# A change to a kernel

A Trainium2 kernel in raw Bass. Each change is traced through the code before it is run; then its result is given, and at the end why.

## The inputs

The reference program's inputs, by name, type and shape:

~~~text
L0_attn_x: float32 [4, 1024, 256]
L0_attn_qkv_w: float32 [256, 768]
L0_attn_qkv_b: float32 [768]
L0_attn_gate_w: float32 [256, 256]
L0_attn_gate_b: float32 [256]
L0_attn_ln_g: float32 [256]
L0_attn_ln_b: float32 [256]
L0_ffn_w_q: float32 [256, 512]
L0_ffn_w_k: float32 [256, 512]
L0_ffn_w_gate: float32 [256, 64]
L0_ffn_value_experts: float32 [8, 8, 256, 64]
L0_ffn_output_experts: float32 [8, 8, 64, 256]
L1_attn_Wq: float32 [256, 256]
L1_attn_bq: float32 [256]
L1_attn_Wk: float32 [256, 256]
L1_attn_bk: float32 [256]
L1_attn_Wv: float32 [256, 256]
L1_attn_bv: float32 [256]
L1_attn_Wo: float32 [256, 256]
L1_attn_bo: float32 [256]
L1_attn_dp_w1: float32 [256, 128]
L1_attn_dp_b1: float32 [128]
L1_attn_ln_g: float32 [128]
L1_attn_ln_b: float32 [128]
L1_attn_dp_w2: float32 [128, 1]
L1_attn_dp_b2: float32 [1]
L1_attn_g_w1: float32 [1, 16]
L1_attn_g_b1: float32 [16]
L1_attn_g_w2: float32 [16, 1]
L1_attn_g_b2: float32 [1]
L1_ffn_w1_w: float32 [1024, 256]
L1_ffn_w1_s: float32 [1024]
L1_ffn_w2_w: float32 [1024, 256]
L1_ffn_w2_s: float32 [1024]
L1_ffn_h1_w: float32 [1024, 1024]
L1_ffn_h1_s: float32 [1024]
L1_ffn_h2_w: float32 [1024, 1024]
L1_ffn_h2_s: float32 [1024]
L1_ffn_w3_w: float32 [256, 1024]
L1_ffn_w3_s: float32 [256]
~~~

## The kernel

This version passes the check below. Parts that the changes do not touch are left out, as marked.

~~~python
from collections import namedtuple
from contextlib import ExitStack
import numpy as np
import concourse.bass as bass
from concourse import mybir
ALU = mybir.AluOpType
ACT = mybir.ActivationFunctionType
F32 = mybir.dt.float32
F32R = mybir.dt.float32r
BF16 = mybir.dt.bfloat16
AX_X = mybir.AxisListType.X
P = 128
D = 256
KC = D // P
SEQS = 4
T = 1024
NT = T // P
HALF = 512
NH = T // HALF
# ... lines 20 to 23 left out
H1, DH1 = 16, 16
# ... lines 25 to 31 left out
        def sb(name, shape, dt=F32):
            return ctx.enter_context(nc.sbuf_tensor("sb_" + name, shape, dt))
        self.ps = ctx.enter_context(nc.psum_tensor("sums", [P, 8 * HALF], F32))
# ... lines 35 to 43 left out
def bank(ps, n, lo=0, hi=HALF, rows=slice(0, P)):
    return ps[rows, n * HALF + lo:n * HALF + hi]
def halves(lo, hi):
    return [(max(lo, h * HALF), min(hi, (h + 1) * HALF)) for h in range(NH) if max(lo, h * HALF) < min(hi, (h + 1) * HALF)]
class Chain:
    def __init__(self, engine, sem):
        self.engine, self.sem, self.n = engine, sem, 0
    def __call__(self, instruction):
        self.n += 1
        instruction.then_inc(self.sem, 1)
        self.engine.wait_ge(self.sem, self.n)
# ... lines 55 to 73 left out
        last = dve.bn_stats(m.stats[:, t, :], m.nx[:, t, :])
# ... lines 75 to 77 left out
        last = dve.bn_aggr(m.moments[:, t, :], m.stats[:, t, :])
# ... lines 79 to 144 left out
def entry_copy(act, m, s, xT, affine=None):
# ... lines 146 to 164 left out
def layer1(nc, ctx, held, m, I, src, dst, former):
    sb = lambda name, shape, dt=F32: ctx.enter_context(nc.sbuf_tensor("l1_" + name, shape, dt))
    wqkv, wgate = sb("wqkv", [P, KC, 3 * D]), sb("wgate", [P, KC, D])
    bqkv, bgate, hbgate = sb("bqkv", [P, 6]), sb("bgate", [P, KC]), sb("hbgate", [P, KC])
    bv, lng, lnb = sb("bv", [P, D]), sb("lng", [P, KC]), sb("lnb", [P, KC])
    qT, kT = sb("qT", [P, KC, T]), sb("kT", [P, KC, T])
    v = sb("v", [P, NT, D + 2])
    gate = sb("gate", [P, 2 * NH, HALF])
# ... lines 173 to 176 left out
    xT, y = sb("xT", [P, KC, T]), m.x
    ld = signals(nc, held, "l1_load", "consts made masks weights ones hb")
# ... lines 179 to 372 left out
def layer2(nc, ctx, held, m, I, src, dst, former):
    sb = lambda name, shape, dt=F32: ctx.enter_context(nc.sbuf_tensor("l2_" + name, shape, dt))
# ... lines 375 to 377 left out
    xT = sb("xT", [P, KC, T])
    vx = sb("vx", [P, NT, H0 // 2, 3 * DH0])
# ... lines 380 to 385 left out
    RK, RT = 4, 4
# ... lines 387 to 412 left out
    MASKS, AHEAD = 3, 3
# ... lines 414 to 421 left out
    ld = signals(nc, held, "l2_load", "gate_in ve_in rest_in cleared ones sel")
# ... lines 423 to 450 left out
        step = Chain(dve, s4.chain)
# ... lines 452 to 484 left out
        for _ in range(times):
# ... lines 486 to 508 left out
    PROJ = 7
# ... lines 510 to 514 left out
        for kc in range(KC):
# ... lines 516 to 518 left out
    def hi_parts(act, c, j):
        kind, n = parts[j]
        cols = slice(n * HALF, (n + 1) * HALF)
        act.wait_ge(s2.qk_mm, 4 * c + j + 1)
# ... lines 523 to 544 left out
    def values(b):
# ... lines 546 to 555 left out
        with nc.Block() as block:
            @block.sync
            def _(sp):
                if b == 0:
                    for tile, name in ((wg, "wg2"), (prio, "prio")):
                        sp.dma_start(tile[:], I[name]).then_inc(ld.gate_in, 16)
# ... lines 562 to 569 left out
            def _(pe):
# ... lines 571 to 578 left out
                if b == 0:
                    for t in range(NT):
                        entry_turn(pe, t, TURN_BANKS)
                    pe.wait_ge(ld.gate_in, 32)
# ... lines 583 to 608 left out
            def _(act):
                def expert_hi(h):
# ... lines 611 to 613 left out
                    act.copy(vhi[:, h % 2, :, :], ve[:, h % 2, :, :]).then_inc(s.ve_hi, 1)
                def take_gates(n):
                    act.wait_ge(s.gates_turned, n + 1)
                    act.copy(gmT[:, n * HALF:(n + 1) * HALF], bank(m.ps, PROJ)).then_inc(s.gmT_ready, 1)
# ... lines 618 to 635 left out
            def _(dve):
                tiles = lambda x: x.rearrange("p (t n) -> p t n", t=NT)
                if b == 0:
                    for t in range(NT):
                        x_lo(dve, t)
                    dve.wait_ge(ld.gate_in, 32)
# ... lines 642 to 644 left out
                for n, (h, t) in enumerate(order):
# ... lines 646 to 650 left out
                    dve.tensor_tensor(by_key(vm[:, n % VM, :]), by_key(bank(m.ps, n % RING)),
                                      gm[:, at:at + NE].unsqueeze(1).to_broadcast([P, DH0, NE]), ALU.mult).then_inc(s.value_masked, 1)
                    if not pooled(n):
                        dve.wait_ge(s.value_masked, n + 1)
                        dve.tensor_reduce(vx[:, t, h // 2, vin(h)], by_key(vm[:, n % VM, :]), AX_X, ALU.add).then_inc(s.v_ready, 1)
# ... lines 656 to 664 left out
            def _(pool):
# ... lines 666 to 672 left out
                if b == 0:
# ... lines 674 to 676 left out
                    pool.memset(vx[:, :, :, DH0:2 * DH0], 1.0).then_inc(ld.ones, 1)
# ... lines 678 to 681 left out
                for n, (h, t) in enumerate(order):
# ... lines 683 to 690 left out
                    if pooled(n):
# ... lines 692 to 695 left out
                        pool.tensor_tensor(vx[:, t, h // 2, vin(h)], slot[:, :, 0], slot[:, :, 1], ALU.add).then_inc(s.pool_v_ready, 1)
    def attention(own, b):
        sb = lambda name, shape, dt=F32: own.enter_context(nc.sbuf_tensor(f"l2b_{name}_{b}", shape, dt))
# ... lines 699 to 703 left out
        through = lambda k: sum(kk <= k for kk, _lo, _hi in units)
# ... lines 705 to 726 left out
        with nc.Block() as block:
            @block.sync
            def _(sp):
# ... lines 730 to 737 left out
                for h in range(H0):
                    if h >= 2:
                        sp.wait_ge(carried[h % 2], carried_to(h - 2))
                    if h >= RK:
                        sp.wait_ge(s.score_mm, U * (h - RK + 1))
                    for k in range(NT):
                        t = NT - 1 - k
                        sp.wait_ge(s.max_read, NT * h + k + 1)
# ... lines 746 to 751 left out
                        if over >= 0 and k == ROW_OUT:
                            sp.wait_ge(s.o_read, over + 1)
# ... lines 754 to 757 left out
                        if over >= 0 and k == SPREAD:
# ... lines 759 to 761 left out
                            sp.dma_start(rden[vcol(over), :], inverse[over:over + 1, :].to_broadcast([DH0, T])).then_inc(s.rden_in, 16)
                sp.wait_ge(s.oe_in, 16)
            @block.tensor
            def _(pe):
                def maxima(h, k):
                    t = NT - 1 - k
                    if k == 0:
                        pe.wait_ge(s.qk_parts, 4 * (h // 2) + 2)
                        pe.wait_ge(s.qk_hi, 4 * (h // 2) + 3)
                    if k == NT // 2:
                        pe.wait_ge(s.qk_hi, 4 * (h // 2) + 4)
                    if h and k <= NT // 2:
                        pe.wait_ge(s.max_read, NT * h + k)
                    elif k >= 2:
                        pe.wait_ge(s.max_read, NT * h + k - 1)
                    for lo, hi in halves(0, (t + 1) * P):
                        pe.matmul(bank(m.ps, max_bank(h, k), lo, hi), qst[:, h % RK, t * P:(t + 1) * P], kst[:, h % RK, lo:hi],
                                  start=True, stop=True)
                    pe.matmul(bank(m.ps, max_bank(h, k), t * P, (t + 1) * P), m.ident16[:, :], m.mask_qk[:, :],
                              start=False, stop=True, skip_group_check=True).then_inc(s.max_mm, 1)
                def scores(h, k):
                    for n, (kk, lo, hi) in enumerate(units, U * h):
# ... lines 784 to 789 left out
                        if n >= 3:
                            pe.wait_ge(s.exp_ready, n - 2)
# ... lines 792 to 795 left out
                        pe.matmul(out, krow[0:ROWS, h % RK, at], qrow[0:ROWS, h % RK, lo:hi], start=False,
                                  stop=True).then_inc(s.score_mm, 1)
                def weighted(h, k):
                    pe.wait_ge(s.exp_ready, U * h + through(k))
                    if k == 0 and h:
                        pe.wait_ge(s.o_read, h)
                    for lo, hi in halves(k * P, T):
                        last = pe.matmul(bank(m.ps, PV, lo, hi), vx[:, k, h // 2, DH0 * (h % 2):DH0 * (h % 2) + P], prob[:, k % 2, lo:hi], start=(k == 0),
                                         stop=True, skip_group_check=True)
                    last.then_inc(s.pv_mm, 1)
                for x in ticks:
# ... lines 807 to 812 left out
                    if has(h1):
                        maxima(h1, k1)
                        if h1 == 0:
                            warm(pe, PROJ, 1)
# ... lines 817 to 819 left out
                    if x in MASK_AT:
                        pe.wait_ge(s.max_read, NT * H0)
                        mask(pe, MASK_AT[x])
            @block.scalar
            def _(act):
                def exps(h, k):
                    for n, (kk, lo, hi) in enumerate(units, U * h):
                        if kk != k:
                            continue
                        act.wait_ge(s.score_mm, n + 1)
                        if NT * h + k >= 2:
                            act.wait_ge(s.pv_mm, NT * h + k - 1)
                        act.activation(prob[:, k % 2, lo:hi], bank(m.ps, n % 3, 0, hi - lo), ACT.Exp,
                                       scale=SCALE0).then_inc(s.exp_ready, 1)
                def head_out(h):
                    act.wait_ge(s.pv_mm, NT * (h + 1))
                    if h >= 2:
                        act.wait_ge(s.o_ready, h - 1)
                    act.copy(od[:, h % 2, :], bank(m.ps, PV, 0, T)).then_inc(s.o_read, 1)
                for x in ticks:
# ... lines 840 to 846 left out
                    if x in SPLIT_HI:
                        es = slice(SPLIT_HI[x] * EH, (SPLIT_HI[x] + 1) * EH)
                        act.wait_ge(s.oe_in, 16)
                        act.copy(ohi0[:, es, :], oe[:, es, :]).then_inc(s3.oe_hi, 1)
# ... lines 851 to 854 left out
            def _(dve):
                for x in ticks:
                    h1, k1 = peaked_in(x)
                    if has(h1):
                        t = NT - 1 - k1
                        dve.wait_ge(s.max_mm, NT * h1 + k1 + 1)
                        dve.reduce_max(mx[:, h1, t:t + 1], bank(m.ps, max_bank(h1, k1), 0, (t + 1) * P), AX_X).then_inc(s.max_read, 1)
# ... lines 862 to 870 left out
                    if x in SPLIT_LO:
                        es = slice(SPLIT_LO[x] * EH, (SPLIT_LO[x] + 1) * EH)
                        dve.wait_ge(s3.oe_hi, SPLIT_LO[x] + 1)
                        dve.wait_ge(s.score_mm, U * (H0 - 2))
# ... lines 875 to 879 left out
            def _(pool):
# ... lines 881 to 886 left out
                step = Chain(pool, s.weight_chain)
# ... lines 888 to 897 left out
                for h in range(DIVIDED):
# ... lines 899 to 902 left out
                    pool.tensor_tensor(oT[vcol(h), h // 2, :], od[vcol(h), h % 2, :], rden[vcol(h), :], ALU.mult).then_inc(s.o_ready, 1)
                pool.wait_ge(s.o_ready, DIVIDED)
                for i in range(AHEAD):
                    route_lo(pool, i)
    def output_experts(own, b):
        sb = lambda name, shape, dt=F32: own.enter_context(nc.sbuf_tensor(f"l2c_{name}_{b}", shape, dt))
# ... lines 909 to 928 left out
        with nc.Block() as block:
            @block.sync
            def _(sp):
# ... lines 932 to 940 left out
                for h in (6, 7):
                    sp.dma_start(rden[vcol(h), :], inverse[h:h + 1, :].to_broadcast([DH0, T])).then_inc(s.last_rden_in, 16)
# ... lines 943 to 955 left out
            def _(pool):
                clear(pool, s2)
                for i in range(AHEAD, len(blocks)):
                    route_lo(pool, i)
            @block.scalar
            def _(act):
                def expert_hi(c, j):
# ... lines 963 to 966 left out
                    act.copy(ohi_of(c, es), oe[:, es, :]).then_inc(s.oe_hi, 1)
                for i in range(AHEAD, len(blocks)):
# ... lines 969 to 983 left out
            def _(dve):
# ... lines 985 to 991 left out
                for i in range(AHEAD, len(blocks)):
# ... lines 993 to 1018 left out
                    if i in last_o_at:
# ... lines 1020 to 1022 left out
                        dve.tensor_tensor(oT[vcol(h), h // 2, cols], od[vcol(h), h % 2, cols], rden[vcol(h), cols],
                                          ALU.mult).then_inc(s.last_o_ready, 1)
# ... lines 1025 to 1030 left out
                for t in range(NT):
                    dve.wait_ge(s.out_mm, len(blocks) - (t < NT // 2))
                    dve.tensor_tensor(m.x[:, t, :], m.x[:, t, :], m.ps[:, t * D:(t + 1) * D], ALU.add).then_inc(s.y_ready, 1)
            @block.tensor
            def _(pe):
                for i in range(AHEAD, len(blocks) + AHEAD):
# ... lines 1037 to 1039 left out
                    k = i - AHEAD
                    c, e, n = blocks[k]
                    if k == 1:
                        pe.wait_ge(s.routed, AHEAD)
# ... lines 1044 to 1055 left out
                    if i == LOGITS_AT:
                        gate_logits(pe)
    for b in range(SEQS):
        values(b)
        with ExitStack() as own:
            attention(own, b)
# ... lines 1062 to 1070 stand in the diff
    GROUPS = H1 // G1
    R = 4 * DH1
    HPC = P // R
    QC = H1 // HPC
    HF = 128
    GF = 16
    wq, wk, wv, wo = sb("wq", [P, KC, D]), sb("wk", [P, KC, D]), sb("wv", [P, KC, D]), sb("wo", [P, KC, D])
    bq, bk, bv, bo = sb("bq", [P, KC]), sb("bk", [P, KC]), sb("bv", [P, D]), sb("bo", [P, D])
    w1 = sb("w1", [P, KC, HF])
    hv = sb("hv", [P, 4, HF])
    gv = sb("gv", [P, 3, GF])
    b2 = sb("b2", [P, 2])
    select = sb("select", [P, 2, 2, 4, P], F32R)
    krow = sb("krow", [P, 1])
    rowpick = sb("rowpick", [P, 2, P], BF16)
# ... lines 1086 to 1091 stand in the diff
    s1 = signals(nc, held, "l3_proj", PROJ3)
    s2 = signals(nc, held, "l3_attn", ATTN3)
    s3 = signals(nc, held, "l3_out", OUT3)
# ... lines 1095 to 1108 stand in the diff
        items = [(c, n, kind) for c in range(KC) for n in range(NH) for kind in (0, 1)]
        VECTOR_FROM = 3
# ... lines 1111 to 1117 stand in the diff
            at, first = 2 * (j % 2), 4 * c + 2 * (j % 2)
            return (m.ps[:, at * HALF:(at + 2) * HALF].rearrange("p (a n) -> p a n", a=2),
                    (kst if kind else qst)[:, first:first + 2, n * HALF:(n + 1) * HALF])
        s = s1
        with nc.Block() as block:
            @block.sync
            def _(sp):
                if b == 0:
                    for signal, pairs in ((ld.hidden_in, ((w1, "w13"), (hv, "hv3"))),
                                          (ld.proj_in, ((wq, "wq3"), (bq, "bq3"), (wk, "wk3"), (bk, "bk3"))),
                                          (ld.select_in, ((given, "select3"), (krow, "krow3"))),
                                          (ld.value_in, ((wv, "wv3"), (bv, "bv3"))),
                                          (ld.drift_in, ((gv, "gv3"), (b2, "b23"))),
                                          (ld.mask_in, ((given_pick, "rowpick3"), (given_mask, "rowmask3"))),
                                          (ld.out_in, ((wo, "wo3"), (bo, "bo3")))):
                        for tile, name in pairs:
                            sp.dma_start(tile[:], I[name]).then_inc(signal, 16)
                    sp.wait_ge(ld.out_in, 32)
            @block.tensor
            def _(pe):
                entry_transpose(pe, m, s)
                for t in range(NT):
                    pe.wait_ge(s.xT_ready, t + 1)
                    if b == t == 0:
                        pe.wait_ge(ld.hidden_in, 32)
                    for c in range(KC):
                        last = pe.matmul(bank(m.ps, HIDDEN, t * HF, (t + 1) * HF), xT[:, c, t * P:(t + 1) * P], w1[:, c, :],
                                         start=(c == 0), stop=(c == KC - 1))
                    last.then_inc(s.h_mm, 1)
                def project(i):
                    c, n, kind = items[i]
                    if i >= 2:
                        pe.wait_ge(s.z_ready, i - 1)
                    for kc in range(KC):
                        last = pe.matmul(bank(m.ps, PROJ + i % 2), (wk if kind else wq)[:, kc, c * P:(c + 1) * P],
                                         xT[:, kc, n * HALF:(n + 1) * HALF], start=(kc == 0), stop=(kc == KC - 1))
                    last.then_inc(s.qk_mm, 1)
                if b == 0:
                    pe.wait_ge(ld.proj_in, 64)
                for i in range(2):
# ... lines 1158 to 1164 stand in the diff
                    pe.wait_ge(s.lo_ready, i + 1)
                    for j in (2 * i, 2 * i + 1):
                        if j >= 2:
                            k = j - 2
                            pe.wait_ge(s.dve_stacked if by_vector(k) else s.act_stacked,
                                       vectors_to(k) if by_vector(k) else scalars_to(k))
                        for a in range(2):
                            r = 2 * (j % 2) + a
# ... lines 1173 to 1187 stand in the diff
            def _(act):
                entry_copy(act, m, s, xT)
                if b == 0:
                    act.wait_ge(ld.proj_in, 64)
                    act.wait_ge(ld.select_in, 32)
                    act.copy(select[:, :, :, :, :].rearrange("p a b r n -> p (a b r n)"), given[:, :]).then_inc(ld.select, 1)
                act.wait_ge(s.var_ready, NT)
                act.activation(sd[:, :], mom[:, :, 1], ACT.Sqrt, bias=m.eps[:, 0:1]).then_inc(s.sd_ready, 1)
                def split(i):
                    c, n, kind = items[i]
                    act.wait_ge(s.qk_mm, i + 1)
                    if i >= RZ:
                        act.wait_ge(s.stack_mm, 2 * (i - RZ + 1))
                    for out in (zhi, z):
                        last = act.activation(out[:, i % RZ, :], bank(m.ps, PROJ + i % 2), ACT.Identity,
                                              bias=(bk if kind else bq)[:, c:c + 1])
                    last.then_inc(s.z_ready, 1)
                for i in range(2):
                    split(i)
                for i in range(len(items)):
                    if i + 2 < len(items):
                        split(i + 2)
                    for j in (2 * i, 2 * i + 1):
                        if not by_vector(j):
                            act.wait_ge(s.stack_mm, j + 1)
                            got, to = spread(j)
                            if items[i][2]:
                                act.activation(to, got, ACT.Identity, bias=krow[:, 0:1]).then_inc(s.act_stacked, 1)
                            else:
                                act.copy(to, got).then_inc(s.act_stacked, 1)
                    if i == GELU_AFTER:
                        act.wait_ge(s.hn_ready, 1)
                        act.activation(h[:, :, :], h[:, :, :], ACT.Gelu).then_inc(s.gelu_ready, 1)
                    if i == G_GELU_AFTER:
                        act.wait_ge(s.g_ready, 1)
                        act.activation(g[:, :, :], g[:, :, :], ACT.Gelu).then_inc(s.g_gelu, 1)
                    if i == TANH_AFTER:
                        act.wait_ge(s.gate_in, 1)
                        act.activation(gate[:, :], drift[:, :], ACT.Tanh, bias=b2[:, 1:2]).then_inc(s.gate_ready, 1)
                if b == 0:
                    act.wait_ge(ld.mask_in, 32)
                    for to, given_part in ((rowpick, given_pick[:, :, :]), (rowmask_qk, given_mask[:, 0, :, :]),
                                           (rowmask_kq, given_mask[:, 1, :, :])):
                        act.copy(to[:, :, :], given_part).then_inc(ld.masks, 1)
            @block.gpsimd
            def _(pool):
                clear(pool, s3)
                clear(pool, sf)
                if b == 0:
                    pool.memset(vx[:, :, :, DH1:], 1.0).then_inc(ld.ones, 1)
                for i in range(len(items)):
                    pool.wait_ge(s.z_ready, i + 1)
                    pool.tensor_tensor(zlo[:, i % RZ, :], z[:, i % RZ, :], zhi[:, i % RZ, :].bitcast(F32),
                                       ALU.subtract).then_inc(s.lo_ready, 1)
# ... lines 1242 to 1247 left out
            def _(dve):
                step = Chain(dve, s.chain)
                over_t = lambda row, w: row.unsqueeze(1).to_broadcast([P, NT, w])
                over_f = lambda col, w: col.unsqueeze(2).to_broadcast([P, NT, w])
                def stack(i):
                    j = 2 * i + 1
                    dve.wait_ge(s.stack_mm, j + 1)
                    got, to = spread(j)
                    if items[i][2]:
# ... lines 1257 to 1271 stand in the diff
                                       over_t(hv[:, 0, :], HF), ALU.add))
                for t in range(NT):
                    last = dve.bn_stats(hst[:, t, :], h[:, t, :])
                step(last)
                for t in range(NT):
                    dve.bn_aggr(mom[:, t, :], hst[:, t, :]).then_inc(s.var_ready, 1)
                dve.wait_ge(s.sd_ready, 1)
                inverse_sd(step, dve, m, r[:, :], mom[:, :, 1], sd[:, :])
                step(dve.tensor_tensor(h[:, :, :], h[:, :, :], over_f(mom[:, :, 0], HF), ALU.subtract))
# ... lines 1281 to 1314 stand in the diff
        steps = [(c, k) for c, (g, n) in enumerate(chunks) for k in keys[n]]
        tiles = [(u, t, lo, hi) for u, (p, n) in enumerate(subs) for t in range(TPH * n, TPH * n + TPH)
                 for lo, hi in halves(0, (t + 1) * P)]
        span = lambda c, k: (max(k * P, chunks[c][1] * HALF), (chunks[c][1] + 1) * HALF)
        last_tile = lambda u: max(i for i, tile in enumerate(tiles) if tile[0] == u)
        combined_to = lambda u, j: 2 * sum(subs[uu][1] for uu in range(u)) + (1 if j < TPH - 1 else 2)
        carried = lambda u: 16 * CARRIES * (u // 2 + 1)
        shifted = (s.even_shifted, s.odd_shifted)
# ... lines 1323 to 1329 left out
        first_pair = last_tile(1) + 1 + AHEAD
        begun = lambda c: scored[steps.index((c, 0))]
        needed = lambda c: peaked[min(last_tile(2 * c + 1) + 1 + AHEAD, len(tiles))]
# ... lines 1333 to 1339 left out
        tiles_to = [min(max(first_pair, sum(v < wanted(x) for v in peaked)), len(tiles)) for x in scored]
# ... lines 1341 to 1346 left out
        with nc.Block() as block:
            @block.sync
            def _(sp):
                for u, (p, n) in enumerate(subs):
                    if u >= 2:
                        sp.wait_ge(shifted[u % 2], carried(u - 2))
                    for j in range(TPH):
                        if n:
                            sp.wait_ge(s.combined, combined_to(u, j))
                        else:
                            sp.wait_ge(s.max_read, last_tile(u) - TPH + j + 2)
                        at = n * HALF + j * P
                        for a in range(2):
                            sp.dma_start(qst[R * a + R // 2:R * a + R // 2 + 1, p, at:at + P].bitcast(F32),
                                         peak[:, u % RP, a, j:j + 1].bitcast(F32)).then_inc(shifted[u % 2], 16)
                fetch_load(sp, m, sf, src[b + 1] if b + 1 < SEQS else dst[0])
            @block.tensor
            def _(pe):
                def maxima_part(i, a):
                    u, t, lo, hi = tiles[i]
                    p, n = subs[u]
                    if i >= 2:
                        pe.wait_ge(s.max_read, i - 1)
# ... lines 1370 to 1378 left out
                def scores_part(i, j, a):
# ... lines 1380 to 1383 left out
                    if part >= SCORE:
                        pe.wait_ge(s.exp_ready, part - SCORE + 1)
# ... lines 1386 to 1391 left out
                        last = pe.matmul(bank(m.ps, part % SCORE, 0, P), rowpick[rows(a), 1, :], rowmask_kq[rows(a), 1, :],
                                         start=False, stop=True, skip_group_check=True)
                    last.then_inc(s.score_mm, 1)
                def weighted(i):
                    c, k = steps[i]
# ... lines 1397 to 1402 stand in the diff
                        last = pe.matmul(bank(m.ps, PV, lo - n * HALF, hi - n * HALF, slice(32 * h, 32 * h + 32)),
                                         vx[:, k, G1 * g + h, :], prob[:, i % RB, h // 2, h % 2, 0:hi - lo],
                                         start=(k == 0), stop=True, skip_group_check=True)
                    last.then_inc(s.pv_mm, 1)
                def maxima(i, a):
                    last = maxima_part(i, 1 - a)
                    if a == 0:
                        return
# ... lines 1411 to 1422 stand in the diff
                    for j in range(2):
                        for a in range(2):
                            scores_part(i, j, a)
                            if share[j]:
                                maxima(share[j][0], a)
                            elif i > steps.index((len(chunks) - 1, 0)):
                                warm(MAX + 1 - a, 1 - a)
                        for t in share[j][1:]:
                            for a in range(2):
                                maxima(t, a)
                    if i >= LAG:
                        weighted(i - LAG)
                for i in range(len(steps) - LAG, len(steps)):
                    weighted(i)
            @block.scalar
            def _(act):
                def out(c):
# ... lines 1440 to 1445 stand in the diff
                    lo, hi = span(c, k)
                    for j in range(2):
                        for a in range(2):
                            part = 4 * i + 2 * j + a
                            act.wait_ge(s.score_mm, part + 1)
                            if i >= RB:
                                act.wait_ge(s.pv_mm, i - RB + 1)
                            act.activation(prob[:, i % RB, j, a, 0:hi - lo], bank(m.ps, part % SCORE, 0, hi - lo), ACT.Exp,
                                           scale=SCALE1).then_inc(s.exp_ready, 1)
                out(len(chunks) - 1)
            @block.vector
            def _(dve):
                for i, (u, t, lo, hi) in enumerate(tiles):
                    p, n = subs[u]
                    out = (peak[:, u % RP] if n == 0 else (low if lo == 0 else high)[:, u % 2])[:, :, t % TPH]
                    if n == 0 and u >= RP:
                        dve.wait_ge(shifted[u % 2], carried(u - RP))
                    dve.wait_ge(s.max_mm, i + 1)
                    dve.reduce_max(out, max_pair(i)[:, :, 0:hi - lo], AX_X).then_inc(s.max_read, 1)
                    joined = slice(0, TPH - 1) if t % TPH == TPH - 2 else slice(TPH - 1, TPH)
                    if n and hi == (t + 1) * P and t % TPH >= TPH - 2:
                        dve.wait_ge(s.max_read, i + 1)
                        if u >= RP:
                            dve.wait_ge(shifted[u % 2], carried(u - RP))
                        dve.tensor_tensor(peak[:, u % RP, :, joined], low[:, u % 2, :, joined], high[:, u % 2, :, joined],
                                          ALU.max).then_inc(s.combined, 1)
                fetch_stats(dve, m, sf)
# ... lines 1473 to 1478 stand in the diff
    def output(own, oraw, b):
        sb = lambda name, shape, dt=F32: own.enter_context(nc.sbuf_tensor(f"l3c_{name}_{b}", shape, dt))
        y = m.x
        rden = sb("rden", [P, 2, H1])
        o = sb("o", [P, 2, D])
        oT = sb("oT", [P, 2, KC, P])
        s = s3
        with nc.Block() as block:
# ... lines 1487 to 1517 left out
            def _(act):
                fetch_sd(act, m, sf)
                for t in range(NT):
# ... lines 1521 to 1523 left out
                    act.copy(oT[:, t % 2, :, :], bank(m.ps, 2 + t % 2, 0, D).rearrange("p (c q) -> p c q", c=KC)).then_inc(s.oT_ready, 1)
            @block.vector
            def _(dve):
                if b == 0:
                    dve.memset(m.ones[:, :], 1.0).then_inc(s.ones, 1)
                dve.tensor_tensor(m.x[:, :, :], m.x[:, :, :], bo[:, :].unsqueeze(1).to_broadcast([P, NT, D]), ALU.add).then_inc(s.bias_added, 1)
                for step in range(NT + 2):
                    if step < NT:
                        t = step
                        heads = bank(m.ps, t % 2).rearrange("p (h k) -> p h k", h=H1)
                        dve.wait_ge(s.turned, t + 1)
                        dve.reciprocal(rden[:, t % 2, :], heads[:, :, DH1]).then_inc(s.rden, 1)
# ... lines 1536 to 1538 left out
                        dve.tensor_tensor(o[:, t % 2, :].rearrange("p (h k) -> p h k", h=H1), heads[:, :, 0:DH1],
                                          rden[:, t % 2, :].unsqueeze(2).to_broadcast([P, H1, DH1]), ALU.mult).then_inc(s.o_ready, 1)
                    if step >= 2:
# ... lines 1542 to 1544 left out
                        dve.tensor_tensor(y[:, t, :], bank(m.ps, 4 + t % 2, 0, D), m.x[:, t, :], ALU.add).then_inc(s.y_ready, 1)
# ... lines 1546 to 1567 left out
    for b in range(SEQS):
        with ExitStack() as own:
            projections(own, b)
        with ExitStack() as own:
            oraw = own.enter_context(nc.sbuf_tensor(f"l3_oraw_{b}", [P, GROUPS, T], F32))
# ... lines 1573 to 1578 left out
NET4 = ("even_nx_in odd_nx_in nx_stats nx_moments nx_sd nx_chain nx_ready transposed x_hi xT_ready x_copied "
        "mm silu_ready mul_ready gelu_ready hi_ready h0_ready h_ready out_mm scaled y_ready even_y_out odd_y_out "
        "y_stats y_moments y_sd y_chain")
WEIGHTS4 = [("w14", KC, HID), ("w24", KC, HID), ("h14", HC, HID), ("h24", HC, HID), ("w34", HC, D)]
def layer4(nc, ctx, held, m, I, src, dst, former):
    sb = lambda name, shape, dt=F32: ctx.enter_context(nc.sbuf_tensor("l4_" + name, shape, dt))
# ... lines 1585 to 1590 left out
    RT, RB, OUTS = 3, 6, HALF // P
# ... lines 1592 to 1597 left out
    ld = signals(nc, held, "l4_load", LOAD4)
# ... lines 1599 to 1614 left out
    with nc.Block() as block:
        @block.tensor
        def _(pe):
            def entry(n, j):
# ... lines 1619 to 1621 left out
                if t >= 2:
                    pe.wait_ge(s.xT_ready, t - 1)
# ... lines 1624 to 1632 left out
            def wait_free(i):
                n, r = divmod(i - RB, per_n)
                if r < 2 * HC:
                    pe.wait_ge(s.mul_ready if r % 2 else s.silu_ready, HC * n + r // 2 + 1)
                else:
                    pe.wait_ge(s.gelu_ready, 2 * HC * n + r - 2 * HC + 1)
            def run(passes):
                def product(i, w, kc, o, hi, lo, ready=None):
                    if i >= RB:
                        wait_free(i)
                    for c in range(kc):
                        if ready is not None:
                            pe.wait_ge(*split_done(ready + c))
                        for part in (hi, lo):
                            last = passes(bank(m.ps, i % RB), w[:, c, o * P:(o + 1) * P], part(c), c == 0 and part is hi,
                                          c == kc - 1 and part is lo)
# ... lines 1649 to 1651 left out
                for n in range(UNITS):
                    x = n % 2
                    pe.wait_ge(s.xT_ready, OUTS * (n + 1))
# ... lines 1655 to 1667 left out
                    for j in range(OUTS):
# ... lines 1669 to 1671 left out
                        if n + 1 < UNITS:
                            pe.wait_ge(s.xT_ready, OUTS * (n + 2))
# ... lines 1674 to 1685 left out
        def _(act):
# ... lines 1687 to 1690 left out
            def next_hi(n, j):
                act.wait_ge(s.transposed, OUTS * n + j + 1)
                act.copy(xhi[:, n % 2, :, j * P:(j + 1) * P],
                         bank(m.ps, OUT + j % 2, 0, D).rearrange("p (c q) -> p c q", c=KC)).then_inc(s.x_hi, 1)
            def hi_part(n, stage, o, ready, count):
                act.wait_ge(ready, count)
                k = chunk(n, stage, o)
                act.copy(uhi[:, slot(n, stage), o, :], made[:, k % RT, :]).then_inc(s.hi_ready, 1)
# ... lines 1699 to 1701 left out
            for n in range(UNITS):
                for o in range(HC + 1):
                    if o < HC:
# ... lines 1705 to 1708 left out
                        act.activation(sil[:, k % 2, :], bank(m.ps, i % RB), ACT.Silu,
# ... lines 1710 to 1718 left out
                for stage in (1, 2):
                    for o in range(HC):
# ... lines 1721 to 1723 left out
                        act.activation(made[:, k % RT, :], bank(m.ps, i % RB), ACT.Gelu,
                                       scale=scale[:, 1 + stage, o:o + 1]).then_inc(s.gelu_ready, 1)
                        hi_part(n, stage, o, s.gelu_ready, HC * (2 * n + stage - 1) + o + 1)
# ... lines 1727 to 1732 left out
        def _(dve):
            x_step = Chain(dve, s.nx_chain)
            y_step = Chain(dve, s.y_chain)
# ... lines 1736 to 1744 left out
            def next_norm(n):
                dve.wait_ge(s.nx_sd, n + 1 - FETCHED)
                inverse_sd(x_step, dve, m, m.rstd[:, half_tiles(n)], m.moments[:, half_tiles(n), 1], m.sd[:, half_tiles(n)])
                for t in range(OUTS * (n % 2), OUTS * (n % 2) + OUTS):
                    dve.tensor_scalar(m.nx[:, t, :], m.nx[:, t, :], m.moments[:, t, 0:1], m.rstd[:, t:t + 1],
                                      ALU.subtract, ALU.mult).then_inc(s.nx_ready, 1)
            def next_lo(n, j):
                dve.wait_ge(s.x_hi, OUTS * n + j + 1)
                at_x = xhi[:, n % 2, :, j * P:(j + 1) * P]
                dve.tensor_tensor(xlo[:, n % 2, :, j * P:(j + 1) * P],
                                  bank(m.ps, OUT + j % 2, 0, D).rearrange("p (c q) -> p c q", c=KC),
                                  at_x.bitcast(F32), ALU.subtract).then_inc(s.xT_ready, 1)
# ... lines 1757 to 1761 left out
            def outputs(n):
                dve.wait_ge(s.x_copied, n + 1)
                for j in range(OUTS):
                    t, there = n * OUTS + j, OUTS * (n % 2) + j
                    dve.wait_ge(s.out_mm, t + 1)
                    dve.tensor_tensor(out[:, j % 2, :], bank(m.ps, OUT + t % 2, 0, D), s3v[:, :], ALU.mult).then_inc(s.scaled, 1)
# ... lines 1768 to 1775 left out
            def normed(n):
                dve.wait_ge(s.y_sd, n + 1)
                inverse_sd(y_step, dve, m, yr[:, n % 2, :], ymom[:, n % 2, :, 1], ysd[:, n % 2, :])
                for j in range(OUTS):
                    there = OUTS * (n % 2) + j
                    dve.tensor_scalar(m.x[:, there, :], m.x[:, there, :], ymom[:, n % 2, j, 0:1], yr[:, n % 2, j:j + 1],
                                      ALU.subtract, ALU.mult).then_inc(s.y_ready, 1)
# ... lines 1783 to 1785 left out
            for n in range(UNITS):
                for o in range(HC):
# ... lines 1788 to 1792 left out
                    dve.scalar_tensor_tensor(made[:, k % RT, :], bank(m.ps, i % RB), scale[:, 1, o:o + 1],
                                             sil[:, (HC * n + o) % 2, :], ALU.mult, ALU.mult).then_inc(s.mul_ready, 1)
# ... lines 1795 to 1808 left out
        def _(pool):
            def residual(n):
# ... lines 1811 to 1816 left out
                pool.tensor_copy(m.x[:, half_tiles(n), :], m.nx[:, half_tiles(n), :]).then_inc(s.x_copied, 1)
# ... lines 1818 to 1827 left out
        def _(sp):
            def load(n):
                if n >= 2:
                    sp.wait_ge(s.transposed, OUTS * (n - 1))
                    sp.wait_ge(s.x_copied, n - 1)
# ... lines 1833 to 1859 left out
        sb = lambda name, shape, dt=F32: ctx.enter_context(nc.sbuf_tensor("sb_" + name, shape, dt))
# ... lines 1861 to 1916 left out
def layout3(i):
    out = np.arange(P)
    copy = out % (4 * DH1) // DH1
# ... lines 1920 to 1956 left out
    I = {name: nc.dram_tensor(name, a.shape, mybir.dt.from_np(a.dtype), kind="ExternalInput").ap() for name, a in arrays.items()}
# ... lines 1958 to 1962 left out
~~~

## The check

Each version is built for the chip and then run in the instruction-level simulator with its race detector on. The run must end, and the outputs must be finite and agree with the reference within bounds. A version can fail by a data race, a semaphore race, a deadlock, NaN or inf, wrong values, a read of memory that it has not written, or a refusal by the build. The simulator fills memory that was never written with NaN and refuses most reads of bytes that still belong to an earlier tile.

## Change 1, to the kernel above

~~~diff
--- before.py
+++ after.py
@@ -1062,9 +1062,9 @@
         with ExitStack() as own:
             output_experts(own, b)
     return Former((ld, s1, s2, s3, s4, sf, st), st.y_out, STORED * SEQS)
-PROJ3 = ("transposed xT_ready x_copied qk_mm z_ready lo_ready stack_mm act_stacked dve_stacked h_mm v_mm v_read chain var_ready sd_ready hn_ready gelu_ready drift_ready "
-         "g_ready g_gelu gate_in gate_ready vx_ready")
-ATTN3 = "max_mm max_read combined even_shifted odd_shifted score_mm exp_ready pv_mm o_read"
+PROJ3 = ("transposed xT_ready x_copied qk_mm z_ready lo_ready stack_mm act_stacked dve_stacked h_mm chain var_ready sd_ready hn_ready gelu_ready drift_ready "
+         "g_ready g_gelu gate_in gate_ready")
+ATTN3 = "v_mm v_read v_chain vx_ready max_mm max_read combined even_shifted odd_shifted score_mm exp_ready pv_mm o_read"
 OUT3 = "bias_added turned rden o_ready turned_back oT_ready out_mm y_ready ones total flag_ready"
 def layer3(nc, ctx, held, m, I, src, dst, former):
     sb = lambda name, shape, dt=F32: ctx.enter_context(nc.sbuf_tensor("l3_" + name, shape, dt))
@@ -1086,6 +1086,7 @@
     rowmask_qk, rowmask_kq = sb("rowmask_qk", [P, 2, P], BF16), sb("rowmask_kq", [P, 2, P], BF16)
     qst, kst = sb("qst", [P, QC, T], F32R), sb("kst", [P, QC, T], F32R)
     vx = sb("vx", [P, NT, H1, 2 * DH1])
+    xT, gate = sb("xT", [P, KC, T]), sb("gate", [P, NT])
     ld = signals(nc, held, "l3_load", "hidden_in proj_in select_in value_in drift_in out_in mask_in ones select masks")
     st = signals(nc, held, "l3_store", "y_out")
     STORED = 16 * NT // 2
@@ -1095,14 +1096,12 @@
     sf = signals(nc, held, "l3_next", FETCH)
     def projections(own, b):
         sb = lambda name, shape, dt=F32: own.enter_context(nc.sbuf_tensor(f"l3a_{name}_{b}", shape, dt))
-        xT = sb("xT", [P, KC, T])
         RZ = 4
         z, zhi, zlo = sb("z", [P, RZ, HALF]), sb("zhi", [P, RZ, HALF], F32R), sb("zlo", [P, RZ, HALF], F32R)
-        v = sb("v", [P, NT, D])
         h = sb("h", [P, NT, HF])
         g = sb("g", [P, NT, GF])
         hst, mom, sd, r = sb("st", [P, NT, 6]), sb("mom", [P, NT, 2]), sb("sd", [P, NT]), sb("r", [P, NT])
-        drift, gate = sb("drift", [P, NT]), sb("gate", [P, NT])
+        drift = sb("drift", [P, NT])
         if b == 0:
             given = sb("select_given", [P, 2 * 2 * 4 * P])
             given_pick, given_mask = sb("pick_given", [P, 2, P]), sb("mask_given", [P, 2, 2, P])
@@ -1111,7 +1110,7 @@
         by_vector = lambda j: j % 2 == 1 and j // 2 >= VECTOR_FROM
         vectors_to = lambda j: sum(by_vector(jj) for jj in range(j + 1))
         scalars_to = lambda j: j + 1 - vectors_to(j)
-        PROJ, HIDDEN, VALUE, WARM = 6, 4, 4, 8
+        PROJ, HIDDEN, WARM = 6, 4, 8
         GELU_AFTER, G_GELU_AFTER, TANH_AFTER = 1, 2, 3
         def spread(j):
             c, n, kind = items[j // 2]
@@ -1158,7 +1157,6 @@
                     project(i)
                 if b == 0:
                     pe.wait_ge(ld.select, 1)
-                    pe.wait_ge(ld.value_in, 32)
                 for i, (c, n, kind) in enumerate(items):
                     if i + 2 < len(items):
                         project(i + 2)
@@ -1173,15 +1171,6 @@
                             pe.matmul(bank(m.ps, r), select[:, kind, 0, r, :], zhi[:, i % RZ, :], start=True, stop=False)
                             last = pe.matmul(bank(m.ps, r), select[:, kind, 1, r, :], zlo[:, i % RZ, :], start=False, stop=True)
                         last.then_inc(s.stack_mm, 1)
-                    t = i
-                    if t < 2:
-                        pe.wait_ge(s.var_ready, NT)
-                    else:
-                        pe.wait_ge(s.v_read, t - 1)
-                    for kc in range(KC):
-                        last = pe.matmul(bank(m.ps, VALUE + t % 2, 0, D), xT[:, kc, t * P:(t + 1) * P], wv[:, kc, :],
-                                         start=(kc == 0), stop=(kc == KC - 1))
-                    last.then_inc(s.v_mm, 1)
                 for _ in range(WARM):
                     pe.matmul(bank(m.ps, PROJ), select[:, 0, 0, 0, :], select[:, 0, 0, :, :], start=True, stop=True)
             @block.scalar
@@ -1257,15 +1246,8 @@
                         dve.tensor_scalar(to, got, krow[:, 0:1], None, ALU.add).then_inc(s.dve_stacked, 1)
                     else:
                         dve.tensor_copy(to, got).then_inc(s.dve_stacked, 1)
-                def value(t):
-                    dve.wait_ge(s.v_mm, t + 1)
-                    dve.tensor_tensor(v[:, t, :], bank(m.ps, VALUE + t % 2, 0, D), bv[:, :], ALU.add).then_inc(s.v_read, 1)
-                def gated(t):
-                    dve.wait_ge(s.v_read, t + 1)
-                    dve.tensor_scalar(vx[:, t, :, 0:DH1], v[:, t, :].rearrange("p (h k) -> p h k", h=H1), gate[:, t:t + 1],
-                                      None, ALU.mult).then_inc(s.vx_ready, 1)
                 if b == 0:
-                    for signal in (ld.hidden_in, ld.value_in, ld.drift_in, ld.select_in):
+                    for signal in (ld.hidden_in, ld.drift_in, ld.select_in):
                         dve.wait_ge(signal, 32)
                 dve.wait_ge(s.h_mm, NT)
                 step(dve.tensor_tensor(h[:, :, :], bank(m.ps, HIDDEN, 0, NT * HF).rearrange("p (t f) -> p t f", t=NT),
@@ -1281,34 +1263,26 @@
                 step(dve.tensor_tensor(h[:, :, :], h[:, :, :], over_f(r[:, :], HF), ALU.mult))
                 step(dve.tensor_tensor(h[:, :, :], h[:, :, :], over_t(hv[:, 1, :], HF), ALU.mult))
                 dve.tensor_tensor(h[:, :, :], h[:, :, :], over_t(hv[:, 2, :], HF), ALU.add).then_inc(s.hn_ready, 1)
-                value(0)
-                value(1)
                 dve.wait_ge(s.gelu_ready, 1)
                 step(dve.tensor_tensor(h[:, :, :], h[:, :, :], over_t(hv[:, 3, :], HF), ALU.mult))
                 step(dve.tensor_reduce(drift[:, :], h[:, :, :], AX_X, ALU.add))
                 step(dve.tensor_scalar(drift[:, :], drift[:, :], b2[:, 0:1], None, ALU.add))
                 step(dve.tensor_tensor(g[:, :, :], over_f(drift[:, :], GF), over_t(gv[:, 0, :], GF), ALU.mult))
                 dve.tensor_tensor(g[:, :, :], g[:, :, :], over_t(gv[:, 1, :], GF), ALU.add).then_inc(s.g_ready, 1)
-                value(2)
                 dve.wait_ge(s.g_gelu, 1)
                 step(dve.tensor_tensor(g[:, :, :], g[:, :, :], over_t(gv[:, 2, :], GF), ALU.mult))
                 dve.tensor_reduce(drift[:, :], g[:, :, :], AX_X, ALU.add).then_inc(s.gate_in, 1)
                 for i in range(VECTOR_FROM, NT):
                     stack(i)
-                    value(i)
-                    if i == VECTOR_FROM:
-                        dve.wait_ge(s.gate_ready, 1)
-                        for t in range(VECTOR_FROM):
-                            gated(t)
-                    gated(i)
     def attention(own, oraw, b):
         sb = lambda name, shape, dt=F32: own.enter_context(nc.sbuf_tensor(f"l3b_{name}_{b}", shape, dt))
         s = s2
         TPH = HALF // P
-        LAG, AHEAD, RB, WARM, CARRIES, RP = 2, 4, 5, 2, 8, 4
+        LAG, AHEAD, RB, CARRIES, RP, VALUES = 2, 4, 5, 8, 4, 3
         peak = sb("peak", [P, RP, 2, TPH], F32R)
         low, high = sb("low", [P, 2, 2, TPH]), sb("high", [P, 2, 2, TPH])
         prob = sb("prob", [P, RB, 2, 2, HALF])
+        v = sb("v", [P, VALUES, D])
         chunks = [(0, 0), (1, 0), *((g, 1) for g in range(GROUPS)), (2, 0), (3, 0)]
         subs = [(2 * g + j, n) for g, n in chunks for j in range(2)]
         keys = [[0, 3, 1, 2], [0, 7, 1, 6, 2, 5, 3, 4]]
@@ -1397,6 +1371,7 @@
                     g, n = chunks[c]
                     lo, hi = span(c, k)
                     pe.wait_ge(s.exp_ready, 4 * i + 4)
+                    pe.wait_ge(s.vx_ready, NT)
                     if k == 0 and c:
                         pe.wait_ge(s.o_read, c)
                     for h in range(G1):
@@ -1411,12 +1386,25 @@
                     last.then_inc(s.max_mm, 1)
                 def warm(at, a):
                     pe.matmul(bank(m.ps, at), select[rows(a), 0, 0, 0, :], select[rows(a), 0, 0, :, :], start=True, stop=True)
-                for i in range(tiles_to[0]):
-                    for a in range(2):
-                        maxima(i, a)
-                    for _ in range(WARM):
+                def value(t):
+                    if t >= VALUES:
+                        pe.wait_ge(s.v_read, t - VALUES + 1)
+                    for kc in range(KC):
+                        last = pe.matmul(bank(m.ps, t % VALUES, 0, D), xT[:, kc, t * P:(t + 1) * P], wv[:, kc, :],
+                                         start=(kc == 0), stop=(kc == KC - 1))
+                    last.then_inc(s.v_mm, 1)
+                if b == 0:
+                    pe.wait_ge(ld.value_in, 32)
+                for i in range(max(tiles_to[0], NT)):
+                    if i < tiles_to[0]:
+                        for a in range(2):
+                            maxima(i, a)
+                    if i < NT:
+                        value(i)
+                    else:
                         for a in range(2):
                             warm(a, a)
+                pe.wait_ge(s.v_read, NT)
                 for i in range(len(steps)):
                     now = list(range(tiles_to[i], tiles_to[i + 1]))
                     share = (now[:(len(now) + 1) // 2], now[(len(now) + 1) // 2:])
@@ -1440,6 +1428,11 @@
                     g, n = chunks[c]
                     act.wait_ge(s.pv_mm, steps.index((c, keys[n][-1])) + 1)
                     act.copy(oraw[:, g, n * HALF:(n + 1) * HALF], bank(m.ps, PV)).then_inc(s.o_read, 1)
+                for t in range(NT):
+                    act.wait_ge(s.v_mm, t + 1)
+                    if t >= VALUES:
+                        act.wait_ge(s.vx_ready, t - VALUES + 1)
+                    act.copy(v[:, t % VALUES, :], bank(m.ps, t % VALUES, 0, D)).then_inc(s.v_read, 1)
                 for i, (c, k) in enumerate(steps):
                     if i - LAG - 1 in finish_in:
                         out(finish_in[i - LAG - 1])
@@ -1473,6 +1466,14 @@
             @block.gpsimd
             def _(pool):
                 clear(pool, s1)
+                step = Chain(pool, s.v_chain)
+                if b == 0:
+                    pool.wait_ge(ld.value_in, 32)
+                for t in range(NT):
+                    pool.wait_ge(s.v_read, t + 1)
+                    step(pool.tensor_tensor(v[:, t % VALUES, :], v[:, t % VALUES, :], bv[:, :], ALU.add))
+                    pool.tensor_scalar(vx[:, t, :, 0:DH1], v[:, t % VALUES, :].rearrange("p (h k) -> p h k", h=H1), gate[:, t:t + 1],
+                                       None, ALU.mult).then_inc(s.vx_ready, 1)
                 if b == 0:
                     for stale in former.signals:
                         clear(pool, stale)
~~~

### Trace

1. The diff, in order.
 - PROJ3/ATTN3: `v_mm v_read vx_ready` move from s1 to s2; `v_chain` is new in s2.
 - `xT` and `gate` become layer-long SBUF tensors; the per-sequence `xT`, `gate` and `v` go from `projections`.
 - `VALUE` goes; PE loses `ld.value_in` and the value matmuls in `projections`.
 - DVE loses `value`, `gated`, their calls and the `ld.value_in` wait.
 - `attention`: WARM goes, VALUES = 3 appears, and `v` becomes [P, 3, D].
 - `weighted` gains a wait on `vx_ready` of NT.
 - PE gets `value(t)` on banks t % 3, a rewritten opening loop with `warm(a, a)` in its else branch, then `wait_ge(s.v_read, NT)`.
 - ACT gets eight copies from banks t % 3 to `v[:, t % VALUES]`.
 - Pool gets the bias add and the gate multiply into `vx`.

2. Semaphores. s1 is cleared by Pool in `attention` (`clear(pool, s1)`), so names used inside `attention` could not stay there; all four are now taken from s2. `v_mm` is raised by PE only, `v_read` by ACT only, `vx_ready` and `v_chain` by Pool only. The clear of s2 is in unprinted lines; s2 already held signals of the same block, and the new names join the same list.

3. Producers of the moved reads. `xT` is written by `entry_copy(act, m, s, xT)` in the `projections` block, and `gate` by the `ACT.Tanh` activation there; the name now resolves to the outer tensor in both functions. `attention` opens a later Block. `wv` and `bv` arrive by DMA: PE has `if b == 0: pe.wait_ge(ld.value_in, 32)` before the first value matmul, and Pool has the same wait before reading `bv`. Two DMAs of 16 make 32, so both loads have landed. The removed waits are replaced for each remaining reader.

4. Legality. Pool reads `v`, `bv`, `gate`, all SBUF, and writes `v` and `vx`, SBUF. The Trainium skill's PSUM page bars GpSimd from PSUM; here ACT performs the evacuation, so this rule is kept. The matmul output is 256 fp32, half a bank. `v` takes 3 KiB per partition in `attention` and `xT` 8 KiB now stays live; the full space sum cannot be formed from the printed lines.

5. Slots of `v`. ACT copy t writes slot t % 3 and waits, for t >= 3, on `vx_ready` >= t - 2. For t = 3: slot 0, `vx_ready` >= 1, so Pool has finished with value 0. For t = 7: slot 1, `vx_ready` >= 5, value 4 used slot 1 and is done. Pool reads after `v_read` >= t + 1, and its in-place add is followed by the `Chain` wait before the multiply reads it. Closed.

6. Value banks between themselves. `value(t)` for t >= 3 waits `v_read` >= t - 2: t = 3 (bank 0) needs 1, so copy 0 is finished; t = 5 (bank 2) needs 3; t = 7 (bank 1) needs 5, copy 4 done. Each value matmul overwrites only a bank already copied. Closed.

7. Could this cycle? PE at value 3 waits ACT copy 0; ACT copy 3 waits Pool's first result; Pool waits ACT copy 0. ACT's copies precede its exps, and PE issues every value before its scores. `maxima(i)` waits `max_read` >= i - 1, from DVE, which in the opening tiles waits only on `max_mm`: subs 0 to 3 come before `u >= RP` matters. `weighted` waits for `vx_ready` 8, which Pool reaches without PE's later work. No cycle is visible.

8. The else branch of the opening loop. `for i in range(max(tiles_to[0], NT))` needs tiles_to[0]. `tiles_to` takes `max(first_pair, ...)`, capped by len(tiles). Subs 0 and 1 are (0, 0) and (1, 0), each with tiles t = 0..3 and one half each, so last_tile(1) = 7 and first_pair = 7 + 1 + 4 = 12. len(tiles) exceeds 12 since more chunks follow. So tiles_to[0] >= 12: trips 0 to 7 run `value(i)`, and trips 8 to 11 at least run `warm(0, 0)` and `warm(1, 1)`.

9. What does `warm` touch? `pe.matmul(bank(m.ps, at), ..., select[rows(a), 0, 0, :, :], start=True, stop=True)` with at = 0 and 1 writes the 4 × 128 = 512 columns of banks 0 and 1. Value 6 was put in bank 6 % 3 = 0 and value 7 in bank 7 % 3 = 1, columns 0 to 255. Are the ACT copies 6 and 7 finished before trip 8?

10. Waits PE has met by then: the last `v_read` wait is `value(7)`'s, at 7 - 3 + 1 = 5, covering copies 0 to 4. In trip 8 `maxima(8, a)` brings `max_read` >= 7, a DVE count; DVE's reduces depend on `max_mm` and not on ACT. Lines of `maxima_part` are left out (1370 to 1378); the printed part names only `max_read`. The full wait `pe.wait_ge(s.v_read, NT)` stands after the loop, behind all the warm matmuls.

11. ACT's side: copy 6 waits `v_mm` >= 7 and `vx_ready` >= 4, copy 7 waits `v_mm` >= 8 and `vx_ready` >= 5. Neither count is tied to PE's warm position. Pool starts behind `clear(pool, s1)` and does two operations per value, so ACT is paced by Pool and tends to lag. `warm(0, 0)` in trip 8 can write bank 0 while ACT copies value 6 from it, or before that copy; `warm(1, 1)` likewise against value 7. The Trainium skill's PSUM page states that a TensorE write and a ScalarE access in one bank and quadrant collide, with no arbitration by hardware.

12. Score banks: the first `scores_part` follows the `v_read` wait of 8, so score writes are clean with respect to the copies. In the earlier version the opening warms met banks 0 and 1 with no reader yet; the move of the values gave those banks readers.

13. Weighing. Semaphores, producers, slots and the cycle check show no fault. The unordered pair of PE warm writes on banks 0 and 1 against ACT copies of values 6 and 7 exists on every sequence, whatever the timing. If the warm lands first the values are also wrong, but a race detector should meet the unordered accesses first. The forecast is a data race in layer 3's attention opening.

Verdict before the run: it fails with a data race (chance of passing: 4 in 100).

### Result

The version failed with a data race.

~~~text
PsumBankConflict: PSUM bank conflict (core 0): Activation READ(sums) and the earlier PE WRITE(sums) both use PSUM bank 0, partitions 0-31, and nothing orders them: the earlier instruction is PE instruction #7919 and engine Activation is only synchronized with PE instructions through #7904.
Prior Instruction I-21194 :  PE Matmult out=[dt.float32@sums_set:[[4096, 128], [1, 512]]] in=[dt.float32r@l3_select_set:[[2048, 64], [1, 512]], dt.float32r@l3_select_set:[[2048, 64], [1, 128]]] start_tensor_calc=True stop_tensor_calc=True tile_size=(64, 128) tile_position=(0, 0) 
Current Instruction I-22926 : ACT TensorCopy wait:S[l3_attn_vx_ready]>=4 out=[dt.float32@l3b_v_0_set:[[768, 128], [1, 256]]] in=[dt.float32@sums_set:[[4096, 128], [1, 256]]]  update:S[l3_attn_v_read]++1
~~~

## Trying a fix

Steps 9 to 11 found it: PE #7919 is `warm(0, 0)` on bank 0, while the ACT copy waiting `vx_ready` >= 4 is t = 6, ordered only through #7904. Both warms need the full `v_read` count first; other banks' users are unprinted, so the wait goes before them.

~~~diff
--- before.py
+++ after.py
@@ -1403,4 +1403,5 @@
                         value(i)
                     else:
+                        pe.wait_ge(s.v_read, NT)
                         for a in range(2):
                             warm(a, a)
~~~

A `v_read` count of 8 puts copies 6 and 7 before any warm write to banks 0 and 1. No cycle arises: by trip 8 every value matmul is issued, and the copies need only `v_mm` and Pool's results, which need nothing later from PE. The wait after the loop stays, for the scores. Remaining risk is a second fault that the race hid, in left-out lines; that seems small. Chance of passing: 90 in 100.

The patched version passed the check.

The patched version was not run on a chip. The wait cures the fault; it also holds `warm(0, 0)`, which writes bank 0, behind copy 7, which reads bank 1, and that order is not needed. "Both warms need the full `v_read` count" is too strong: `warm(0, 0)` needs 7, for copy 6; only `warm(1, 1)` needs 8. The wait after the loop adds no order now, because the `else` branch runs at least four times.

## Why change 1 failed

The rule is on the Trainium skill's PSUM page: TensorE and ScalarE must not use one bank and quadrant at once, and the hardware does not arbitrate. Before the change, the values used banks 4 and 5 inside `projections`, away from these warms. A chip is exposed too: if the two meet, the page gives PSUM_COLLISION and wrong reads; a warm that lands first replaces the value.

The trace in hindsight. The forecast was right. Steps 8 to 11 decided it. Steps 2, 4 and 10 rested partly on left-out lines: the clear of s2, the space total and the rest of `maxima_part`. The result settles the doubt in step 10: nothing there ordered PE behind copy 6. The patched version differs only by the added wait, so the semaphores, slots and space of the other steps pass the check in it.

To carry over. When matmul results are moved into PSUM banks that other matmuls also write, warm-up matmuls included, check for each bank that a wait for its evacuation stands before the next write to that bank, not only before the next write whose result is used.
